# A change to a kernel

A Trainium2 kernel in raw Bass. Each change is traced through the code before it is run; then its result is given, and at the end why.

## The inputs

The reference program's inputs, by name, type and shape:

~~~text
x: float32 [3125, 256]
src: int32 [50000]
dst: int32 [50000]
edge_type_8: int32 [50000]
edge_weight: float32 [50000]
L0_gnn_weight: float32 [256, 256]
L0_gnn_bias: float32 [256]
L1_gnn_weight: float32 [8, 256, 256]
L1_gnn_bias: float32 [256]
~~~

## The kernel

This version passes the check below. Parts that the changes do not touch are left out, as marked.

~~~python
import concourse.bass as bass
from concourse import mybir
from contextlib import ExitStack
def gnn_kernel(nc, x, src, dst, etype, ew, w0, b0, w1, b1, out):
    f32, i32 = mybir.dt.float32, mybir.dt.int32
    bf16, f16, f32r = mybir.dt.bfloat16, mybir.dt.float16, mybir.dt.float32r
    ALU = mybir.AluOpType
    ACT = mybir.ActivationFunctionType
    ds = bass.ds
    P = 128
    N, D = x.shape
    E = src.shape[0]
    R = w1.shape[0]
    KC = D // P
    NB = -(-N // P)
    NFULL = N // P
    NREST = N - NFULL * P
    NP = NB * P
    EP = 125
    EC = E // EP
    CH = 2
    CCS = (200, 200, 110, 135, 155)
    NS = len(CCS)
    CC = max(CCS)
    G = 5
    OFF = [sum(CCS[0 if s < CH else CH:s]) for s in range(NS)]
    TGS = [-(-EP * c // P) for c in CCS]
    TS = [tg + NB - 1 for tg in TGS]
    T, TG = max(TS), max(TGS)
    MS = [sum(TS[:s]) for s in range(NS + 1)]
    GS = [sum(TGS[:s]) for s in range(NS + 1)]
    FR = 4
    SR = FR * G
# ... lines 34 to 38 left out
    RR = 32
    ENDING = 20
    assert EP * EC == E and sum(CCS[:CH]) == EC == sum(CCS[CH:])
    assert all(c % G == 0 and EP * c % P and tg % RF == 0 and t % LAG == 0 and P < t <= 2 * P and RR < tg < 256
# ... lines 43 to 50 left out
    def chain(m):
        return every(m) * NB
    def place_step(m, j):
        first, last = chain(m) + 24, TS[m] - ENDING + 2
        return first + j * (last - first) // (PAIRS - 1)
    TU = 5
    SG = 8
# ... lines 58 to 67 stand in the diff
    def begins(s, k):
        return EP * CCS[s] * k // (NB - 1 if last_apart(s) else NB)
    def ends(s, k):
        return TS[s] if k == NB - 1 else begins(s, k + 1) // P + k + 1
    ENDED = [ends(NS - 1, k) for k in range(NB)]
    READY = [ends(CH - 1, k) for k in range(NB)]
    NEED = [[t - min(k for k in range(NB) if t < ends(s, k)) for t in range(TS[s])] for s in range(NS)]
    assert all(0 <= b - a <= 1 for n in NEED for a, b in zip(n, n[1:])) and all(n[-1] == tg - 1 for n, tg in zip(NEED, TGS))
    RANK_UNIT = 32768
    Q = 32
    PARTS = ((0, RANK_UNIT), (Q, P), (2 * Q, 1))
# ... lines 79 to 85 stand in the diff
    KEY_LOW = 16
    table0 = nc.dram_tensor("table0", [NP, D], f32, kind="Internal").ap()
    table1 = nc.dram_tensor("table1", [R * NP, D], f32, kind="Internal").ap()
    tables = (table0, table1)
    scattered = nc.dram_tensor("scattered", [P * T, 2], f32, kind="Internal").ap()
    back_rows = scattered.rearrange("(p t) k -> p (t k)", p=P)
    def col0(s):
        return CP + sum(CCS[1:s]) if s else 0
    ctx = ExitStack()
    with ctx:
# ... lines 96 to 101 left out
        def sb_over(under, name, shape, dt, off=0):
            return nc.alloc_sbuf_tensor_at(name, shape, dt, offset=at[under] + off)
        def sem(name):
            return ctx.enter_context(nc.semaphore(name))
# ... lines 106 to 109 left out
        tape = sb("tape", [EP, 4 * Q], bf16)
        rank_w = sb("rank_w", [EP, EP], bf16)
        ident_q = sb("ident_q", [NB, KP])
        sel = sb("sel", [KP, NB], bf16)
        sel_w = sb("sel_w", [KP, NB, EP], bf16)
# ... lines 115 to 119 left out
        x_sb = sb_under("x_sb", [P, NB, D])
        x1_sb = sb("x1_sb", [P, NB, D])
        agg1 = x_sb
        st_sum = sb("st_sum", [P, NB])
        st_sq = sb("st_sq", [P, NB])
        st_mean = sb("st_mean", [P, NB])
# ... lines 126 to 128 left out
        bn6 = sb("bn6", [P, NB, 6])
        mv = sb("mv", [P, NB, 2])
# ... lines 131 to 133 left out
        w1_lo = sb_over("w1_sb", "w1_lo", [P, KC, R, D], f32r)
        src_i, dst_i, type_i = (sb(f"edge_i{k}", [EP, EC], i32) for k in range(3))
        ew_part = [sb_under(f"ew_part{k}", [EP, EC]) for k in range(3)]
        bucket = sb("bucket", [EP, CC], f16)
        hi16 = [sb(f"hi16_{k}", [EP, CC], f16) for k in range(2)]
        lo16 = [sb(f"lo16_{k}", [EP, CC], f16) for k in range(2)]
        hi32, lo32 = ([sb_over(f"ew_part{k}", f"{n}32_{k}", [EP, CC], f32, off=j * CC * 4) for k in range(2)]
                      for j, n in enumerate(("hi", "lo")))
        pos_t = [sb(f"pos_t{k}", [EP, CC]) for k in range(2)]
        pos_p = [sb(f"pos_p{k}", [EP, CC], f16) for k in range(2)]
        tmp_i = sb("tmp_i", [EP, CC], i32)
        dec = [sb(f"dec{k}", [P, T]) for k in range(4)]
        scratch = [d[0:EP, 0:CC] for d in dec]
# ... lines 147 to 150 left out
        pos_acc = sb("pos_acc", [EP, 2 * CC])
        mask = sb("mask", [EP, NB * CC], bf16)
# ... lines 153 to 177 left out
        at_tile = [sb(f"at_tile{k}", [P, 2, TG]) for k in range(2)]
        idx_T = sb("idx_T", [P, 2, P])
        oh_t = sb("oh_t", [EP, SR, T], bf16)
        oh_p = sb("oh_p", [EP, FR, P, G], f16)
        oh_f = [sb(f"oh_f{k}", [EP, FR, P, G], f16) for k in range(2)]
        idx = [sb(f"idx{k}", [P, T], i32) for k in range(2)]
        local = [sb(f"local{k}", [P, T]) for k in range(2)]
# ... lines 185 to 195 stand in the diff
        stage0 = sb_over("rows", "stage0", [P, 2, D], f32, off=(2 + 2 * TU) * D * 4)
        rest0 = (4 + 2 * TU) * D * 4
        pay = sb_over("rows", "pay", [EP, CQ, 2], f32, off=rest0)
        place = sb_over("rows", "place", [EP, CQ], i32, off=rest0 + -(-CQ * 8 // 32) * 32)
        assert rest0 + -(-CQ * 8 // 32) * 32 + CQ * 4 <= HELD * D * 4
        back = sb_over("x_sb", "back", [P, T, 2], f32)
        assert T * 8 <= 2 * D * 4
        rows1 = sb_over("w1_hi", "rows1", [P, RR, D], f32)
        assert RR * D * 4 == 2 * KC * R * D * 4 and at["w1_sb"] == at["w1_hi"] + KC * R * D * 4
        done = rows0[:, 0:NB, :]
        oh_m = sb("oh_m", [P, OR, P])
        oh_f0 = [sb_over("w1_hi" if k < 3 else "w1_sb", f"oh_f0_{k}", [EP, FR, P, G], f16 if k < 2 else bf16,
                         off=k % 3 * FR * P * G * 2) for k in range(5)]
        oh_p0 = sb_over("w1_sb", "oh_p0", [EP, FR, P, G], f16, off=2 * FR * P * G * 2)
        assert 3 * FR * P * G * 2 <= KC * R * D * 4
        stage1 = sb_over("x_sb", "stage1", [P, SG, 2 * D], f32)
# ... lines 212 to 218 stand in the diff
        def bank_h0(k):
            return bank[(5, 3)[k % 2]][:, 0:D].rearrange("p (k n) -> p k n", k=KC)
        def bank_t0(k):
            return bank[(4, 2)[k % 2]][:, 0:D]
        def ring_of(s):
            return (oh_p0, oh_f0) if s < CH else (oh_p, oh_f)
# ... lines 225 to 239 left out
        def place_bank(s, j):
            return (bank[2] if s == 0 and j % 2 else RANK)[0:EP, :]
# ... lines 242 to 251 left out
        s_ident = sem("s_ident")
        s_zero = sem("s_zero")
        s_zeroed = sem("s_zeroed")
        s_pay = sem("s_pay")
        s_scat = sem("s_scat")
        s_back = sem("s_back")
# ... lines 258 to 263 stand in the diff
        s_mask = sem("s_mask")
        s_first = sem("s_first")
        s_places = sem("s_places")
        s_min = sem("s_min")
        s_diag = sem("s_diag")
# ... lines 269 to 276 stand in the diff
        s_ended = sem("s_ended")
        s_tilerow = sem("s_tilerow")
        s_tileoff = sem("s_tileoff")
        s_positions = sem("s_positions")
        s_x1 = sem("s_x1")
        s_agginit = sem("s_agginit")
# ... lines 283 to 290 left out
        s_stats = [sem(f"s_stats{i}") for i in range(2)]
        s_std = [sem(f"s_std{i}") for i in range(2)]
        s_norm = [sem(f"s_norm{i}") for i in range(2)]
        s_h = [sem(f"s_h{i}") for i in range(2)]
# ... lines 295 to 302 left out
        s_stored1 = [sem(f"s_stored1_{u}") for u in range(SG)]
# ... lines 304 to 310 left out
        s_rows = [sem(f"s_rows{u}") for u in range(RR)]
# ... lines 312 to 318 left out
        def _(sp):
            def edges(a):
                return a.rearrange("(p c) -> p c", p=EP)
            sp.dma_start(dst_i[:, :], edges(dst)).then_inc(s_dst, 16)
            sp.dma_start(src_i[:, :], edges(src)).then_inc(s_edges, 16)
            sp.dma_start(type_i[:, :], edges(etype)).then_inc(s_edges, 16)
# ... lines 325 to 341 stand in the diff
                             w1[:, k * P:(k + 1) * P, :].rearrange("r p d -> p r d")).then_inc(s_w, 16)
            table1_rows = table1.rearrange("(r n) d -> n r d", r=R)
            sp.wait_ge(s_tileoff, CH)
            for k in range(NB):
                _, (row,) = nc.values_load_multi_w_load_instructions(
                    ready_row[0:1, k:k + 1], engines=[mybir.EngineType.SP], min_val=0, max_val=(NB - 1) * P,
                    skip_runtime_bounds_check_because="ready_row holds block numbers times P")
                for g in range(G1):
                    q = k * G1 + g
                    sp.wait_ge(s_bankfree, q + 1)
                    sp.dma_start(table1_rows[ds(row, P), 2 * g:2 * g + 2, :],
                                 stage1[:, q % SG, :].rearrange("p (r d) -> p r d", r=2)).then_inc(s_stored1[q % SG], 16)
            sp.wait_ge(s_tileoff, NS)
            for k in range(NB - 1):
                _, (row,) = nc.values_load_multi_w_load_instructions(
                    done_row[0:1, k:k + 1], engines=[mybir.EngineType.SP], min_val=0, max_val=(NB - 2) * P,
                    skip_runtime_bounds_check_because="done_row holds block numbers times P, the last block's last")
                sp.wait_ge(s_final, k + 1)
                sp.dma_start(out[ds(row, P), :], done[:, k, :]).then_inc(s_out, 16)
            sp.wait_ge(s_final, NB)
            sp.dma_start(out[NFULL * P:N, :], done[0:NREST, NB - 1, :]).then_inc(s_out, 16)
            sp.wait_ge(s_out, 16 * NB)
        @block.gpsimd
        def _(pool):
# ... lines 366 to 373 left out
            nc.gpsimd.memset(x_sb[:, NFULL, :], 0.0).then_inc(s_const, 1)
            nc.gpsimd.iota(iota_g16[:, :, :], pattern=[[1, P], [0, G]], base=0, channel_multiplier=0,
                           **allow).then_inc(s_const, 1)
            pool.wait_ge(s_zeroed, 32)
            pool.wait_ge(s_pay, 1)
            pool.nop(nofuse=True)
            for c in range(CQ):
                pool.indirect_dma_start(
                    out=scattered[:, :], out_offset=bass.IndirectOffsetOnAxis(ap=place[:, c:c + 1], axis=0),
# ... lines 383 to 389 stand in the diff
            def gathers(s, table):
                pool.wait_ge(s_index, s + 1)
                for t in range(TGS[s]):
                    g = GS[s] + t
                    if t % RF == 0:
                        before_t, m = t + RF - 1 - RR, s
# ... lines 396 to 400 left out
                    pool.indirect_dma_start(
                        out=ring_rows(s)[:, g % RR, :], out_offset=None, in_=table[:, :],
                        in_offset=bass.IndirectOffsetOnAxis(ap=idx[s % 2][:, t:t + 1], axis=0),
                    ).then_inc(s_rows[g % RR], 16)
            for s in range(CH):
                gathers(s, table0)
            for q in range(NB * G1 - SG, NB * G1):
                pool.wait_ge(s_stored1[q % SG], 16 * (q // SG + 1))
            for s in range(CH, NS):
                gathers(s, table1)
        @block.scalar
        def _(act):
# ... lines 413 to 436 stand in the diff
                act.wait_ge(s_ohp, group + (col0(s) // G + 1))
                if s == 0:
                    fields = ((4, ew_part[2]),) if cols >= MORE else ((3, ew_part[1]), (4, ew_part[2]))
                elif s < CH:
                    fields = ((2, ew_part[0]), (3, ew_part[1]), (4, ew_part[2]))
                else:
                    fields = ((0, hi32[s % 2]), (1, lo32[s % 2]))
                places, into = ring_of(s)
                for v in range(G):
                    for k, f in fields:
                        last = nc.scalar.activation(into[k][:, r, :, v], places[:, r, :, v], ACT.Copy,
                                                    scale=f[:, cols + v:cols + v + 1])
                    last.then_inc(s_fieldready, 1)
            act.wait_ge(s_norm[0], 1)
            act.wait_ge(s_ewpart, 1)
            def table0_part(c):
                for b in range(NB):
                    k = b % TU
                    if c == FIRST[b]:
                        if b >= TU:
                            act.wait_ge(s_tp[0], b - TU + 1)
                        nc.scalar.activation(h0[:, k, :], x_sb[:, b, :], ACT.Relu, bias=shift[:, b:b + 1],
                                             scale=rstd[:, b:b + 1]).then_inc(s_h[0], 1)
# ... lines 460 to 469 left out
            for c in range(FIRST[-1] + 25):
                if c < CP and c % G == 0:
                    scaled_fields(0, c // G, c // G % FR, c)
                table0_part(c)
            def sort_group(s, c):
                scaled_fields(s, c // G, c // G % FR, c + (OFF[s] if s < CH else 0))
# ... lines 476 to 482 stand in the diff
                nc.scalar.activation(w1_hi[:, k, :, :], w1_sb[:, k, :, :], ACT.Copy).then_inc(s_whi, 1)
            x1_flat = x1_sb[:, :, :].rearrange("p b d -> p (b d)")
            def table_part(t):
                for k in range(NB):
                    if t == READY[k] + 6:
                        act.wait_ge(s_stats[1], k + 1)
                        nc.scalar.activation(st_std[:, k:k + 1], mv[:, k, 1:2], ACT.Sqrt,
                                             bias=eps_t[:, 0:1]).then_inc(s_std[1], 1)
                    if t == READY[k] + 10:
                        _, (off,) = nc.values_load_multi_w_load_instructions(
# ... lines 493 to 496 left out
                        if k >= HR:
                            act.wait_ge(s_tp[1], k + 1 - HR)
                        nc.scalar.activation(h_ring[:, k % HR, :], x1_flat[:, ds(off, D)], ACT.Relu,
                                             bias=shift[:, k:k + 1], scale=rstd[:, k:k + 1]).then_inc(s_h[1], 1)
                    if t == READY[k] + 15:
                        act.wait_ge(s_tp[1], k + 1)
                        if k >= HR:
                            act.wait_ge(s_mm[1], (k + 1 - HR) * G1)
                        nc.scalar.activation(hT_hi[:, k % HR, :, :], transposed, ACT.Copy).then_inc(s_hT[1], 1)
                    for g in range(G1):
                        if t == READY[k] + 21 + 2 * g:
                            q = k * G1 + g
                            act.wait_ge(s_mm[1], q + 1)
                            if q >= SG:
                                act.wait_ge(s_stored1[q % SG], 16 * (q // SG))
                            nc.scalar.activation(stage1[:, q % SG, :], table_bank(q)[:, :],
# ... lines 513 to 519 left out
            for q in range(NB * G1 - SG, NB * G1):
                act.wait_ge(s_stored1[q % SG], 16 * (q // SG + 1))
# ... lines 522 to 526 left out
        def _(dve):
            steps = [0]
            def step(ins):
                steps[0] += 1
                ins.then_inc(s_dve, 1)
                dve.wait_ge(s_dve, steps[0])
# ... lines 533 to 537 left out
            V.tensor_scalar(tape[:, :], iota_q16[0:EP, :, :].rearrange("p a q -> p (a q)"), float(NB - 1), None,
                            ALU.is_equal)
            V.scalar_tensor_tensor(rank_w[:, :], ident[0:EP, 0:EP], -OTHER, before[0:EP, 0:EP], ALU.mult, ALU.add)
            for at_p, _ in PARTS:
                last = V.tensor_scalar(sel[at_p:at_p + Q, :], iota_t16[at_p:at_p + Q, 0:NB], float(at_p),
                                       part[at_p:at_p + Q, 0:1], ALU.add, ALU.is_equal)
            step(last)
            for at_p, unit in PARTS[:2]:
                last = V.tensor_scalar(sel[at_p:at_p + Q, :], sel[at_p:at_p + Q, :], float(unit), None, ALU.mult)
            step(last)
# ... lines 548 to 552 left out
            def buckets(s):
                node = dst_i if s < CH else src_i
                step(V.tensor_scalar(own(tmp_i, s), chunk(node, s), 7, None, ALU.logical_shift_right))
                step(V.tensor_copy(own(bucket, s), own(tmp_i, s)))
            def keys(s):
                node, other = (dst_i, src_i) if s < CH else (src_i, dst_i)
                hi, lo = (hi16, lo16) if s < CH else (hi32, lo32)
# ... lines 560 to 564 left out
                if s >= CH:
                    step(V.tensor_copy(as_f, chunk(type_i, s)))
                    step(V.scalar_tensor_tensor(row_f, as_f, float(NP), row_f, ALU.mult, ALU.add))
# ... lines 568 to 570 left out
                step(V.scalar_tensor_tensor(as_f, key_hi, -float(KEY_LOW), row_f, ALU.mult, ALU.add))
                step(V.tensor_scalar(own(hi[s % 2], s), key_hi, 1.0, None, ALU.add))
                step(V.scalar_tensor_tensor(own(lo[s % 2], s), as_f, float(P), key_lo, ALU.mult, ALU.add))
# ... lines 574 to 577 left out
            def masks(s, b):
                V.tensor_scalar(mask[:, b * CCS[s]:(b + 1) * CCS[s]], own(bucket, s), iota_p[0:EP, b:b + 1], None,
                                ALU.is_equal).then_inc(s_mask, 1)
            def count_ahead(s, piece=None):
# ... lines 582 to 584 left out
                if piece in (None, 1):
                    step(V.tensor_tensor_scan(own(ahead, s), own(in_column, s), own(in_column, s), 0.0, ALU.add, ALU.max))
            def counts(s):
                return ahead[0:NB, CCS[s] - 1:CCS[s]]
            def first_places(s, piece=None):
                n = CCS[s]
                if piece in (None, 0):
                    step(V.scalar_tensor_tensor(own(first_i, s), own(ahead, s), col_first[:, 0:1], own(in_column, s),
                                                ALU.add, ALU.subtract))
# ... lines 594 to 602 left out
            def take_places(s, j):
                dve.wait_ge(s_places, j + (s * PAIRS + 1))
                dve.wait_ge(s_min, j + s * PAIRS)
                acc = first_half(s) if j == PAIRS - 1 else both_halves(s)
                V.tensor_tensor(acc, acc, place_bank(s, j)[:, 0:CCS[s] if j == PAIRS - 1 else 2 * CCS[s]],
                                ALU.min).then_inc(s_min, 1)
            def block_edges(s, piece=None):
                count_ahead(s, piece)
                if piece in (None, 2):
                    V.tensor_scalar(diag[:, :], ident_q[:, :], counts(s), None, ALU.mult).then_inc(s_diag, 1)
            def rank_chain(s, u):
# ... lines 614 to 621 left out
                if u in (21, 22):
                    step_tiles(s, u - 21)
            def order_keys(s, piece=None):
                if piece in (None, 0):
                    late = 2.0 ** 20 if last_apart(s) else 0.0
                    iota_q = iota_q16[0:NB, 0:3, :].rearrange("p a q -> p (a q)")
                    V.tensor_scalar(order_row[:, :], iota_q, float(NB - 1), late, ALU.is_equal, ALU.mult)
                    step(V.tensor_scalar(order_col[:, :], part[0:NB, :], float(NB - 1), late, ALU.is_equal, ALU.mult))
                    V.tensor_tensor(order_row[:, :], order_row[:, :], iota_q, ALU.add)
                    step(V.tensor_tensor(order_col[:, :], order_col[:, :], part[0:NB, :], ALU.add))
                if piece in (None, 1):
                    dve.wait_ge(s_keyrow, s + 1)
                    V.scalar_tensor_tensor(key_row[:, :], RANK[0:NB, 208:208 + KP], 32.0, order_row[:, :], ALU.mult, ALU.add)
                    step(V.scalar_tensor_tensor(key_col[:, :], counts(s), 32.0, order_col[:, :],
                                                ALU.mult, ALU.add))
                    step(V.tensor_scalar(fewer[:, :], key_row[:, :], key_col[:, 0:1], None, ALU.is_gt))
                    V.tensor_scalar(lie_before[:, :], fewer[:, :], counts(s), None, ALU.mult).then_inc(s_fewer, 1)
            def begin_blocks(s, piece=None):
                if piece in (None, 0):
# ... lines 641 to 643 left out
                    step(V.scalar_tensor_tensor(col_first[:, :], col_rank[:, :], float(RANK_UNIT), column(0),
                                                ALU.mult, ALU.add))
                if piece in (None, 1, 2, 3):
                    first_places(s, None if piece is None else piece - 1)
                if piece in (None, 4):
                    step(V.tensor_tensor(begin_end[:, 1:2], begin_end[:, 0:1], counts(s), ALU.add))
# ... lines 650 to 652 left out
                if piece in (None, 5):
                    V.tensor_tensor(col_start[0:NB, :], begin_end[:, 0:1], col_rank[0:NB, :], ALU.add)
                    V.scalar_tensor_tensor(col_end[0:NB, :], begin_end[:, 1:2], 1.0, col_rank[0:NB, :], ALU.add, ALU.add)
# ... lines 656 to 659 left out
            def step_tiles(s, piece=None):
                k, n_steps = s % 3, TS[s]
                if piece in (None, 0):
                    dve.wait_ge(s_tilerow, s + 1)
                    V.tensor_scalar(tile_off[k][:, 0:n_steps], RANK[0:1, 0:n_steps], -float(D), float((NB - 1) * D), ALU.mult, ALU.min)
                    V.tensor_tensor(step_tile[:, 0:n_steps], iota_t16[0:1, 0:n_steps], RANK[0:1, T:T + n_steps], ALU.add)
                    for h in range(2):
                        n = steps_of(s, h)
                        last = V.tensor_scalar(tile_col[0:n, h:h + 1], RANK[0:n, 2 * T + h:2 * T + h + 1], part[0:n, 0:1],
                                               float(h * P), ALU.add, ALU.add)
                    if s in (CH - 1, NS - 1):
                        row, off = (done_row, done_off) if s == NS - 1 else (ready_row, ready_off)
                        V.tensor_scalar(row[:, :], RANK[0:1, 448:448 + NB], float(P), None, ALU.mult)
                        V.tensor_scalar(off[:, :], RANK[0:1, 448:448 + NB], float(D), None, ALU.mult)
                    step(last)
                if piece in (None, 1):
                    step(V.tensor_scalar(slot_off[k][:, 0:n_steps], step_tile[:, 0:n_steps], float(GS[s]), None, ALU.add))
                    for h in range(2):
                        n = steps_of(s, h)
                        V.tensor_scalar(at_tile[s % 2][0:n, h, 0:TGS[s]], iota_t16[0:n, 0:TGS[s]], tile_col[0:n, h:h + 1], None,
                                        ALU.is_equal)
                    step(V.tensor_scalar(slot_off[k][:, 0:n_steps], slot_off[k][:, 0:n_steps], RR - 1, D.bit_length() - 1,
                                         ALU.bitwise_and, ALU.logical_shift_left))
                    V.sem_inc(s_tileoff, 1)
            def positions(s):
                dve.wait_ge(s_min, (s + 1) * PAIRS)
# ... lines 686 to 690 left out
                step(V.tensor_scalar(as_i, as_f, OTHER, None, ALU.add))
# ... lines 692 to 695 left out
                V.tensor_tensor(own(pos_t[s % 2], s), tile_f, rank_f, ALU.add)
# ... lines 697 to 699 left out
            group_of = [EP, P, G]
            def over_places(a, c):
                return a[:, c:c + G].rearrange("p (m g) -> p m g", m=1).broadcast_to(group_of)
            def sort_fields(s, c, group, r):
                places, into = ring_of(s)
                dve.wait_ge(s_sortfree, c + (G + col0(s)))
                V.tensor_tensor(places[:, r, :, :], iota_g16[0:EP, :, :], over_places(pos_p[s % 2], c),
                                ALU.is_equal).then_inc(s_ohp, 1)
                if s < CH:
                    dve.wait_ge(s_ohp, group + col0(s) // G + 1)
                    V.tensor_tensor(into[0][:, r, :, :], places[:, r, :, :], over_places(hi16[s % 2], c), ALU.mult)
                    V.tensor_tensor(into[1][:, r, :, :], places[:, r, :, :], over_places(lo16[s % 2], c), ALU.mult)
                if s == 0:
                    V.tensor_tensor(into[2][:, r, :, :], places[:, r, :, :], over_places(ew16[0], c), ALU.mult)
                    if c >= MORE:
                        V.tensor_tensor(into[3][:, r, :, :], places[:, r, :, :], over_places(ew16[1], c), ALU.mult)
            def sort_tile(s, c):
                V.tensor_scalar(oh_t[:, c % SR, 0:TS[s]], iota_t16[0:EP, 0:TS[s]], pos_t[s % 2][:, c:c + 1], None,
# ... lines 718 to 720 left out
            def decode_index(s):
# ... lines 722 to 726 left out
                step(V.scalar_tensor_tensor(dec_f, dec_g, float(KEY_LOW * P), sorted_field(s, 1), ALU.mult, ALU.add))
                if s == 0:
                    dve.wait_ge(s_back, 16)
                    step(V.tensor_tensor(dec_f, dec_f, back[:, :, 0], ALU.add))
                step(V.tensor_copy(dec_i, dec_f))
                step(V.tensor_scalar(dec_j, dec_i, 7, None, ALU.logical_shift_right))
                V.tensor_scalar(steps_wide(idx[q], s).bitcast(f32), dec_j, -float(KEY_LOW), 0.0, ALU.add,
                                ALU.max).then_inc(s_idxstep, 1)
            def turn_index(s):
                dve.wait_ge(s_idxturned, s + 1)
                for h in range(2):
                    last = V.tensor_copy(idx_T[0:steps_of(s, h), h, :], index_steps(s, h))
                last.then_inc(s_idxT, 1)
# ... lines 740 to 742 left out
            def decode_local(s):
# ... lines 744 to 749 left out
                step(V.tensor_scalar(dec_g, dec_f, 0.0, -2.0 * P, ALU.is_equal, ALU.mult))
                step(V.tensor_tensor(at, at, dec_g, ALU.add))
                if s < CH:
                    step(V.tensor_copy(dec_g, sorted_field(s, 2)))
                    step(V.tensor_tensor(dec_g, dec_g, sorted_field(s, 3), ALU.add))
                    step(V.tensor_tensor(weight, dec_g, sorted_field(s, 4), ALU.add))
                if s == 0:
                    step(V.tensor_tensor(weight, weight, back[:, :, 1], ALU.add))
                V.sem_inc(s_decoded, 1)
            def one_hot(s, t):
                slot = (MS[s] + t) % OR
                if s < CH:
                    V.tensor_scalar(oh_m[:, slot, :], iota_p[:, :], local[s % 2][:, t:t + 1],
                                    ew_s[s % 2][:, t:t + 1], ALU.is_equal, ALU.mult).then_inc(s_ohm, 1)
# ... lines 764 to 766 left out
            def offsets(s, t):
                _, got = nc.values_load_multi_w_load_instructions(
                    tile_off[s % 3][0:1, t:t + LAG], engines=[mybir.EngineType.DVE], min_val=0,
                    max_val=(NB - 1) * D, skip_runtime_bounds_check_because="step_tiles() clamps them")
                return got
            def accumulate(s, off, t):
                acc = (x1_sb if s < CH else agg1)[:, :, :].rearrange("p b d -> p (b d)")
                dve.wait_ge(s_acc, MS[s] + t + 1)
                V.tensor_tensor(acc[:, ds(off, D)], acc[:, ds(off, D)], message_bank(s, t), ALU.add).then_inc(s_acc, 1)
# ... lines 776 to 808 left out
            def rank_side(m, t):
                s, gap = m + 2, every(m)
                if t % gap == 1 and t // gap < NB:
                    masks(s, t // gap)
                if chain(m) <= t < chain(m) + 23:
                    rank_chain(s, t - chain(m))
                for j in range(PAIRS):
# ... lines 816 to 835 left out
            def phase(m):
                if m + 2 < NS:
                    buckets(m + 2)
# ... lines 839 to 843 left out
            buckets(0)
            for b in range(NB):
                masks(0, b)
# ... lines 847 to 853 left out
            for j in range(PAIRS):
                take_places(0, j)
            positions(0)
            scattered_cols = slice(CP, CCS[0])
            V.tensor_copy(pay[:, :, 1], ew_f[:, scattered_cols])
            V.scalar_tensor_tensor(pay[:, :, 0], hi16[0][:, scattered_cols], float(KEY_LOW * P),
                                   lo16[0][:, scattered_cols], ALU.mult, ALU.add)
            V.scalar_tensor_tensor(place[:, :], pos_p[0][:, scattered_cols], float(T), pos_t[0][:, scattered_cols],
                                   ALU.mult, ALU.add).then_inc(s_pay, 1)
            step(V.tensor_copy(ew16[0][:, :], ew_f[:, :]))
            V.tensor_copy(ew_part[0][:, :], ew16[0][:, :])
            step(V.tensor_tensor(ew_f[:, :], ew_f[:, :], ew16[0][:, :], ALU.subtract))
# ... lines 866 to 890 stand in the diff
                    order_keys(1)
                if c == 52:
                    begin_blocks(1)
                if c == 62:
# ... lines 895 to 911 stand in the diff
            decode_local(0)
            for u in range(AH):
# ... lines 914 to 920 stand in the diff
                if t in (4, 8):
                    k = t // 4 - 1
                    dve.wait_ge(s_whi, k + 1)
                    V.tensor_tensor(w1_lo[:, k, :, :], w1_sb[:, k, :, :], w1_hi[:, k, :, :].bitcast(f32),
                                    ALU.subtract).then_inc(s_wlo, 1)
                for k in range(NB):
                    if t == READY[k] + LAG:
                        _, (off,) = nc.values_load_multi_w_load_instructions(
                            ready_off[0:1, k:k + 1], engines=[mybir.EngineType.DVE], min_val=0,
# ... lines 930 to 935 stand in the diff
                        V.bn_aggr(mv[:, k, :], bn6[:, k, :]).then_inc(s_stats[1], 1)
                    if t == READY[k] + LAG + 6:
                        dve.wait_ge(s_std[1], k + 1)
                        V.reciprocal(rstd[:, k:k + 1], st_std[:, k:k + 1]).then_inc(s_recip, 1)
                    if t == READY[k] + LAG + 7:
                        dve.wait_ge(s_recip, k + 1)
                        V.scalar_tensor_tensor(shift[:, k:k + 1], mv[:, k, 0:1], -1.0, rstd[:, k:k + 1],
                                               ALU.mult, ALU.mult).then_inc(s_norm[1], 1)
                    if t == READY[k] + 19:
                        dve.wait_ge(s_hT[1], k + 1)
                        if k >= HR:
# ... lines 947 to 952 stand in the diff
            for t in range(TS[1], TS[1] + TAIL):
                table_part(t)
                if t == TS[1] + 7:
                    keys(CH + 1)
                if t == TS[1] + 11:
                    positions(CH + 1)
            for q in range(NB * G1 - SG, NB * G1):
                dve.wait_ge(s_stored1[q % SG], 16 * (q // SG + 1))
# ... lines 961 to 966 left out
            def output(t):
# ... lines 968 to 971 left out
                if k < NB - 1:
                    _, (off,) = nc.values_load_multi_w_load_instructions(
                        done_off[0:1, k:k + 1], engines=[mybir.EngineType.DVE], min_val=0, max_val=(NB - 1) * D,
                        skip_runtime_bounds_check_because="done_off holds block numbers times D")
                    got, own = agg_flat[:, ds(off, D)], x1_flat[:, ds(off, D)]
                else:
                    got, own = agg1[:, k, :], x1_sb[:, k, :]
                V.scalar_tensor_tensor(done[:, k, :], got, 0.0, own, ALU.max, ALU.add).then_inc(s_final, 1)
# ... lines 980 to 982 left out
        def _(pe):
            TE = nc.tensor
            pe.sem_inc(s_sortfree, SR)
            def count_block(s, b):
                if b == 0 and s:
                    pe.wait_ge(s_min, s * PAIRS)
                    pe.wait_ge(s_tileoff, s)
                pe.wait_ge(s_mask, s * NB + b + 1)
                last = TE.matmul(totals(s), tape[:, NB - 1 - b:NB - 1 - b + KP], mask[:, b * CCS[s]:(b + 1) * CCS[s]],
                                 start=(b == 0), stop=(b == NB - 1))
                if b == NB - 1:
                    last.then_inc(s_total, 1)
# ... lines 995 to 1003 left out
            def spread_places(s, j):
# ... lines 1005 to 1012 left out
                if j >= ahead_of:
                    pe.wait_ge(s_min, s * PAIRS + j + 1 - ahead_of)
# ... lines 1015 to 1017 left out
                for n, b in enumerate(bs):
                    last = TE.matmul(into[:, n * n_cols:(n + 1) * n_cols], sel_w[:, b, :], first16[:, 0:n_cols],
                                     start=False, stop=(n == len(bs) - 1))
                last.then_inc(s_places, 1)
            def step_tiles(s):
                pe.wait_ge(s_ended, s + 1)
                kw = dict(start=True, stop=True)
                TE.matmul(RANK[0:1, 0:TS[s]], part[0:NB, 0:1], ended[:, 0:TS[s]], **kw)
                TE.matmul(RANK[0:1, T:T + TS[s]], col_rank[0:NB, 0:1], ended[:, 0:TS[s]], **kw)
                for h in range(2):
                    n = steps_of(s, h)
                    TE.matmul(RANK[0:n, 2 * T + h:2 * T + h + 1], ended[:, h * P:h * P + n], col_rank[0:NB, 0:1], **kw)
                TE.matmul(RANK[0:1, 448:448 + NB], part[0:NB, 0:1], at_rank[:, :], **kw).then_inc(s_tilerow, 1)
            def turn_index(s):
                pe.wait_ge(s_idxstep, s + 1)
                steps = idx[s % 2][:, :].bitcast(f32)
                for h in range(2):
                    last = TE.transpose(index_steps(s, h), steps[:, h * P:h * P + steps_of(s, h)], ident[:, :])
                last.then_inc(s_idxturned, 1)
            def tile_index(s):
                pe.wait_ge(s_idxT, s + 1)
                for h in range(2):
                    n = steps_of(s, h)
                    last = TE.matmul(index_tiles(s), idx_T[0:n, h, :], at_tile[s % 2][0:n, h, 0:TGS[s]],
                                     start=(h == 0), stop=(h == 1))
                last.then_inc(s_idxtile, 1)
            def sort_edges(s, kind):
                for k in range(0, NSF[s], 2):
                    w = TS[s] * min(2, NSF[s] - k)
                    last = TE.matmul(bank[SB[k // 2]][:, 0:w], zeros16[0:EP, 0:P], zeros16[0:EP, 0:w],
                                     start=(kind == "open"), stop=(kind == "close"))
                if kind == "close":
                    last.then_inc(s_sorted, 1)
            def sort_column(s, c):
# ... lines 1052 to 1054 left out
                for k in range(NSF[s]):
                    last = TE.matmul(sorted_field(s, k), fields[k][:, c // G % FR, :, c % G], oh_t[:, c % SR, 0:TS[s]],
                                     start=False, stop=False)
                last.then_inc(s_sortfree, 1)
            rows_flat = [ring_rows(s)[:, :, :].rearrange("p r d -> p (r d)") for s in range(NS)]
            def slots(s, t):
                _, got = nc.values_load_multi_w_load_instructions(
                    slot_off[s % 3][0:1, t:t + LAG], engines=[mybir.EngineType.PE], min_val=0,
                    max_val=(RR - 1) * D, skip_runtime_bounds_check_because="step_tiles() masks them")
                return got
            def step_message(m, t, slot):
                pe.wait_ge(s_ohm, MS[m] + t + 1)
                if t == 0 or NEED[m][t] > NEED[m][t - 1]:
                    g = GS[m] + NEED[m][t]
                    pe.wait_ge(s_rows[g % RR], 16 * (g // RR + 1))
                if t % 2 == 0 and MS[m] + t >= message_ring(m, t):
                    pe.wait_ge(s_acc, MS[m] + t + 3 - message_ring(m, t))
                TE.matmul(message_bank(m, t), oh_m[:, (MS[m] + t) % OR, :], rows_flat[m][:, ds(slot, D)],
# ... lines 1073 to 1098 left out
            def ranks(m, t):
                s, gap = m + 2, every(m)
                if t % gap == gap - 1 and t // gap < NB:
                    count_block(s, t // gap)
# ... lines 1103 to 1106 left out
                if t == chain(m) + 18:
                    step_tiles(s)
                for j in range(PAIRS):
# ... lines 1110 to 1112 left out
            for b in range(NB):
                count_block(0, b)
            key_rows(0)
            begin_blocks(0)
            for j in range(PAIRS):
# ... lines 1118 to 1122 left out
            step_tiles(0)
            def table0_part(c):
                for b in range(NB):
                    if c == FIRST[b] + 4:
                        pe.wait_ge(s_h[0], b + 1)
                        if b > 1:
                            pe.wait_ge(s_hT[0], b - 1)
                        for j in range(KC):
                            last = TE.transpose(bank_h0(b)[:, j, :], h0[:, b % TU, j * P:(j + 1) * P], ident[:, :])
                        last.then_inc(s_tp[0], 1)
                    if c == FIRST[b] + 15:
                        pe.wait_ge(s_hT[0], b + 1)
                        if b > 1:
                            pe.wait_ge(s_staged, b - 1)
                        for j in range(KC):
                            last = TE.matmul(bank_t0(b), hT0[:, b % TU, j, :], w0_sb[:, j, :],
                                             start=(j == 0), stop=(j == KC - 1))
                        last.then_inc(s_mm[0], 1)
# ... lines 1141 to 1148 stand in the diff
                    begin_blocks(1)
                if c == 54:
                    step_tiles(1)
                if c >= 66 and (c - 66) % 4 == 0 and (c - 66) // 4 < PAIRS:
                    spread_places(1, (c - 66) // 4)
            for c in range(CP, FIRST[-1] + 16):
                table0_part(c)
# ... lines 1156 to 1159 left out
            def table_part(t):
                for k in range(NB):
                    if t == READY[k] + 13:
                        pe.wait_ge(s_h[1], k + 1)
                        if k:
                            pe.wait_ge(s_hlo, k)
                        for j in range(KC):
                            last = TE.transpose(transposed[:, j, :], h_ring[:, k % HR, j * P:(j + 1) * P], ident[:, :])
                        last.then_inc(s_tp[1], 1)
                    half = t - READY[k] - 18
                    if 0 <= half < G1 * KC:
# ... lines 1171 to 1176 left out
                        for v, (h, w) in enumerate(((hT_hi, w1_hi), (hT_hi, w1_lo), (hT_lo, w1_hi))):
                            last = TE.matmul(table_bank(q)[:, :], h[:, k % HR, j, :],
                                             w[:, j, 2 * g:2 * g + 2, :].rearrange("p r d -> p (r d)"),
                                             start=(j + v == 0), stop=(j == KC - 1 and v == 2))
                        if j == KC - 1:
                            last.then_inc(s_mm[1], 1)
# ... lines 1183 to 1191 left out
def kernel(**inputs):
# ... lines 1193 to 1202 left out
    for i, (shape, dtype) in enumerate(_OUTS):
# ... lines 1204 to 1208 left out
~~~

## The check

Each version is built for the chip and then run in the instruction-level simulator with its race detector on. The run must end, and the outputs must be finite and agree with the reference within bounds. A version can fail by a data race, a semaphore race, a deadlock, NaN or inf, wrong values, a read of memory that it has not written, or a refusal by the build. The simulator fills memory that was never written with NaN and refuses most reads of bytes that still belong to an earlier tile.

## Change 1, to the kernel above

~~~diff
--- before.py
+++ after.py
@@ -58,10 +58,10 @@
     HR = 2
     TAIL = 28
     G1 = R // 2
-    CP = 125
+    CP = 130
     CQ = CCS[0] - CP
     FIRST = [b * 9 // 2 for b in range(NB)]
-    MORE = 75
+    MORE = 45
     assert CP % G == 0 and MORE % G == 0 and FIRST[-1] < CP and NB == TU * TU
     def last_apart(s):
         return s == NS - 1
@@ -79,7 +79,7 @@
     KP = 3 * Q
     OTHER = 2.0 ** 20
     PAIRS = (NB + 1) // 2
-    HEAD = 18
+    XP = ((0, 6), (6, 12), (12, 18), (18, NFULL))
     HELD = 20
     NSF = (5, 5, 2, 2, 2)
     EPS = 1e-5
@@ -185,11 +185,10 @@
         ew_s = [sb(f"ew_s{k}", [P, T]) for k in range(2)]
         rows0 = sb_under("rows", [P, RR, D])
         before = sb_over("rows", "before", [P, P], f32, off=HELD * D * 4)
-        bias0 = sb_over("rows", "bias0", [P, D], f32, off=HELD * D * 4 + P * 4)
-        past_bias = HELD * D * 4 + P * 4 + D * 4
-        ew_f = sb_over("rows", "ew_f", [EP, EC], f32, off=past_bias)
-        ew16 = [sb_over("rows", f"ew16_{k}", [EP, EC], bf16, off=past_bias + EC * 4 + k * EC * 2) for k in range(2)]
-        assert past_bias + EC * 8 <= RR * D * 4
+        past = HELD * D * 4 + P * 4
+        ew_f = sb_over("rows", "ew_f", [EP, EC], f32, off=past)
+        ew16 = [sb_over("rows", f"ew16_{k}", [EP, EC], bf16, off=past + EC * 4 + k * EC * 2) for k in range(2)]
+        assert past + EC * 8 <= RR * D * 4
         w0_sb = sb_over("rows", "w0_sb", [P, KC, D], f32)
         h0 = sb_over("rows", "h0", [P, TU, D], f32, off=2 * D * 4)
         hT0 = sb_over("rows", "hT0", [P, TU, KC, P], f32, off=(2 + TU) * D * 4)
@@ -212,7 +211,8 @@
         h_ring = sb_over("x_sb", "h_ring", [P, HR, D], f32, off=SG * 2 * D * 4)
         hT_hi = sb_over("x_sb", "hT_hi", [P, HR, KC, P], f32r, off=(SG * 2 + HR) * D * 4)
         hT_lo = sb_over("x_sb", "hT_lo", [P, HR, KC, P], f32r, off=(SG * 2 + 2 * HR) * D * 4)
-        assert (SG * 2 + 3 * HR) * D * 4 <= NB * D * 4
+        bias0 = sb_over("x_sb", "bias0", [P, D], f32, off=(SG * 2 + 3 * HR) * D * 4)
+        assert (SG * 2 + 3 * HR + 1) * D * 4 <= NB * D * 4
         bank = [ctx.enter_context(nc.psum_tensor(f"bank{i}", [P, 512], f32)) for i in range(8)]
         SB = (0, 1, 6)
         RANK = bank[7]
@@ -258,6 +258,7 @@
         s_dst = sem("s_dst")
         s_edges = sem("s_edges")
         s_x = sem("s_x")
+        s_xpart = [sem(f"s_xpart{k}") for k in range(len(XP))]
         s_w = sem("s_w")
         s_bias = sem("s_bias")
         s_dve = sem("s_dve")
@@ -269,8 +270,7 @@
         s_keyrow = sem("s_keyrow")
         s_selected = sem("s_selected")
         s_selw = sem("s_selw")
-        s_headstats = sem("s_headstats")
-        s_bn = sem("s_bn")
+        s_biased = sem("s_biased")
         s_total = sem("s_total")
         s_fewer = sem("s_fewer")
         s_ordered = sem("s_ordered")
@@ -325,17 +325,22 @@
             sp.dma_start(ew_f[:, :], edges(ew)).then_inc(s_edges, 16)
             sp.wait_ge(s_const, 2)
             sp.dma_start(x_sb[0:NREST, NFULL, :], x[NFULL * P:N, :]).then_inc(s_x, 16)
-            sp.dma_start(x_sb[:, 0:NFULL, :],
-                         x[0:NFULL * P, :].rearrange("(b p) d -> p b d", p=P)).then_inc(s_x, 16)
+            x_blocks = x[0:NFULL * P, :].rearrange("(b p) d -> p b d", p=P)
+            for k, (lo, hi) in enumerate(XP):
+                sp.dma_start(x_sb[:, lo:hi, :], x_blocks[:, lo:hi, :]).then_inc(s_xpart[k], 16)
             sp.dma_start(w0_sb[:, :, :], w0.rearrange("(k p) d -> p k d", p=P)).then_inc(s_w, 16)
-            sp.dma_start(bias0[:, :], b0.partition_broadcast(P)).then_inc(s_bias, 16)
             sp.dma_start(bias1[:, :], b1.partition_broadcast(P)).then_inc(s_bias, 16)
             sp.wait_ge(s_zero, 1)
             for k in range(2):
                 sp.dma_start(back_rows[:, k * T:(k + 1) * T], zeros16[:, :].bitcast(f32)).then_inc(s_zeroed, 16)
+            sp.wait_ge(s_stats[0], 2 * NB)
+            sp.dma_start(x1_sb[0:NREST, NFULL, :], x[NFULL * P:N, :]).then_inc(s_x1, 16)
+            sp.dma_start(x1_sb[:, 0:NFULL, :], x_blocks).then_inc(s_x1, 16)
             for b in range(NB):
                 sp.wait_ge(s_staged, b + 1)
                 sp.dma_start(table0[b * P:(b + 1) * P, :], stage0[:, b % 2, :]).then_inc(s_stored0[b % 2], 16)
+            sp.wait_ge(s_h[0], NB)
+            sp.dma_start(bias0[:, :], b0.partition_broadcast(P)).then_inc(s_bias, 16)
             sp.wait_ge(s_sorted, CH)
             for k in range(KC):
                 sp.dma_start(w1_sb[:, k, :, :],
@@ -383,7 +388,6 @@
                     in_=pay[:, c, :], in_offset=None).then_inc(s_scat, 16)
             pool.wait_ge(s_scat, 16 * CQ)
             pool.wait_ge(s_h[0], 2)
-            pool.wait_ge(s_x1, 2)
             pool.dma_start(back[:, :, :].rearrange("p t k -> p (t k)"), back_rows).then_inc(s_back, 16)
             for k in range(2):
                 pool.wait_ge(s_stored0[k], (NB + 1 - k) // 2 * 16)
@@ -413,24 +417,25 @@
             act.wait_ge(s_selected, 1)
             nc.scalar.activation(sel_w[:, :, :], sel[:, :].rearrange("p (b e) -> p b e", e=1).broadcast_to([KP, NB, EP]),
                                  ACT.Copy).then_inc(s_selw, 1)
-            act.wait_ge(s_x, 32)
             act.wait_ge(s_const, 2)
             def mean(b):
-                nc.scalar.activation(x1_sb[:, ds(b, 1), :], x_sb[:, ds(b, 1), :], ACT.Identity, scale=-1.0 / D,
-                                     accum_out=st_mean[:, ds(b, 1)]).then_inc(s_stats[0], 1)
+                nc.scalar.activation(x1_sb[:, b, :], x_sb[:, b, :], ACT.Identity, scale=-1.0 / D,
+                                     accum_out=st_mean[:, b:b + 1]).then_inc(s_stats[0], 1)
             def deviation(b):
-                nc.scalar.activation(x1_sb[:, ds(b, 1), :], x_sb[:, ds(b, 1), :], ACT.Square,
-                                     bias=st_mean[:, ds(b, 1)],
-                                     accum_out=st_sq[:, ds(b, 1)]).then_inc(s_stats[0], 1)
-            mean(0)
-            with act.Fori(1, HEAD) as b:
-                mean(b)
-            act.wait_ge(s_stats[0], HEAD)
-            deviation(0)
-            with act.Fori(1, HEAD) as b:
-                deviation(b)
-            act.wait_ge(s_stats[0], 2 * HEAD)
-            act.wait_ge(s_headstats, 1)
+                nc.scalar.activation(x1_sb[:, b, :], x_sb[:, b, :], ACT.Square, bias=st_mean[:, b:b + 1],
+                                     accum_out=st_sq[:, b:b + 1]).then_inc(s_stats[0], 1)
+            act.wait_ge(s_x, 16)
+            mean(NFULL)
+            act.wait_ge(s_stats[0], 1)
+            deviation(NFULL)
+            for k, (lo, hi) in enumerate(XP):
+                act.wait_ge(s_xpart[k], 16)
+                for b in range(lo, hi):
+                    mean(b)
+                act.wait_ge(s_stats[0], 2 + lo + hi)
+                for b in range(lo, hi):
+                    deviation(b)
+            act.wait_ge(s_stats[0], 2 * NB)
             nc.scalar.activation(st_std[:, :], st_sq[:, :], ACT.Sqrt, bias=eps_t[:, 0:1],
                                  scale=1.0 / D).then_inc(s_std[0], 1)
             def scaled_fields(s, group, r, cols):
@@ -476,7 +481,6 @@
             def phase(m):
                 for c in range(0, CCS[m + 1], G):
                     sort_group(m + 1, c)
-            act.wait_ge(s_x1, NB)
             phase(0)
             act.wait_ge(s_w, 16 * (1 + KC))
             for k in range(KC):
@@ -866,25 +870,17 @@
             step(V.tensor_copy(ew16[1][:, :], ew_f[:, :]))
             V.tensor_copy(ew_part[1][:, :], ew16[1][:, :])
             V.tensor_tensor(ew_part[2][:, :], ew_f[:, :], ew16[1][:, :], ALU.subtract).then_inc(s_ewpart, 1)
-            dve.wait_ge(s_x, 32)
-            for b in range(HEAD, NB):
-                V.bn_stats(bn6[:, b, :], x_sb[:, b, :]).then_inc(s_bn, 1)
-            for b in range(HEAD, NB):
-                dve.wait_ge(s_bn, b - HEAD + 1)
-                last = V.bn_aggr(mv[:, b, :], bn6[:, b, :])
-            step(last)
-            V.tensor_scalar(st_mean[:, HEAD:NB], mv[:, HEAD:NB, 0], -1.0, None, ALU.mult)
-            V.tensor_scalar(st_sq[:, HEAD:NB], mv[:, HEAD:NB, 1], float(D), None, ALU.mult).then_inc(s_headstats, 1)
             dve.wait_ge(s_std[0], 1)
             step(V.reciprocal(rstd[:, :], st_std[:, :]))
             step(V.tensor_tensor(shift[:, :], st_mean[:, :], rstd[:, :], ALU.mult))
             V.sem_inc(s_norm[0], 1)
-            def init_block(b):
-                V.tensor_tensor(x1_sb[:, ds(b, 1), :], x_sb[:, ds(b, 1), :],
-                                bias0[:, :].rearrange("p (b d) -> p b d", b=1), ALU.add).then_inc(s_x1, 1)
             def rank_part(c):
-                if c < NB:
-                    masks(1, c)
+                if c == 1:
+                    step_tiles(0)
+                if c == 2:
+                    buckets(1)
+                if 3 <= c < 3 + NB:
+                    masks(1, c - 3)
                 if c == 32:
                     block_edges(1)
                 if c == 42:
@@ -895,17 +891,12 @@
                     step_tiles(1)
                 if c >= 74 and (c - 74) % 4 == 0:
                     take_places(1, (c - 74) // 4)
-            step_tiles(0)
-            buckets(1)
-            dve.wait_ge(s_bias, 32)
             dve.wait_ge(s_const, 3)
             for c in range(CP):
                 if c % G == 0:
                     sort_fields(0, c, c // G, c // G % FR)
                 sort_tile(0, c)
                 rank_part(c)
-                if c % 5 == 4:
-                    init_block(c // 5)
             decode_index(0)
             turn_index(0)
             tile_index(0)
@@ -914,7 +905,7 @@
                 one_hot(0, u)
             keys(1)
             positions(1)
-            dve.wait_ge(s_x1, NB)
+            dve.wait_ge(s_x1, 32)
             phase(0)
             x1_flat = x1_sb[:, :, :].rearrange("p b d -> p (b d)")
             def table_part(t):
@@ -930,6 +921,9 @@
                             max_val=(NB - 1) * D,
                             skip_runtime_bounds_check_because="ready_off holds block numbers times D")
                         dve.wait_ge(s_acc, MS[1] + READY[k] + 1)
+                        V.tensor_tensor(x1_flat[:, ds(off, D)], x1_flat[:, ds(off, D)], bias0[:, :],
+                                        ALU.add).then_inc(s_biased, 1)
+                        dve.wait_ge(s_biased, k + 1)
                         V.bn_stats(bn6[:, k, :], x1_flat[:, ds(off, D)]).then_inc(s_agg, 1)
                     if t == READY[k] + LAG + 1:
                         dve.wait_ge(s_agg, k + 1)
@@ -947,6 +941,7 @@
                             dve.wait_ge(s_mm[1], (k + 1 - HR) * G1)
                         V.tensor_tensor(hT_lo[:, k % HR, :, :], transposed, hT_hi[:, k % HR, :, :].bitcast(f32),
                                         ALU.subtract).then_inc(s_hlo, 1)
+            dve.wait_ge(s_bias, 32)
             buckets(CH + 1)
             steps_of_phase(1, side=both_sides(1), after=table_part)
             last_sums(1)
@@ -1141,8 +1136,8 @@
             for c in range(CP):
                 sort_column(0, c)
                 table0_part(c)
-                if c < NB:
-                    count_block(1, c)
+                if 4 <= c < 4 + NB:
+                    count_block(1, c - 4)
                 if c == 33:
                     key_rows(1)
                 if c == 44:
~~~

### Trace

1. The diff in order.
 - CP 125→130, MORE 75→45; CQ goes 75→70. HEAD is replaced by XP, four block ranges.
 - bias0 moves from "rows" to "x_sb" at (SG*2+3*HR)*D*4; ew_f and ew16 move down by D*4 in "rows".
 - Semaphores: s_xpart[4] and s_biased are new; s_headstats and s_bn go.
 - SP: x arrives in four parts; x1_sb is loaded from x after s_stats[0] reaches 2*NB; bias0 is loaded after s_h[0] reaches NB.
 - Pool: the wait on s_x1 before the `back` load goes.
 - ACT: mean and deviation run over all blocks, unrolled; the wait on s_x1 goes.
 - DVE: the bn head and init_block go; step_tiles(0), buckets(1) and masks(1) shift; s_x1 wait becomes 32; the bias add sits in table_part; s_bias wait 32 moves before phase 1.
 - PE: count_block(1) runs at c-4.

2. Constants. NB == TU*TU = 25, so NFULL is 24 with NREST positive (x_sb[:, NFULL] is memset). XP covers 0..24. CP % G = 130 % 5 = 0, MORE % G = 0. FIRST[-1] = 24*9//2 = 108 < 130. CQ = 70. col0(s) = CP + sums; col0(1)=130, divisible by 5. OFF, MS and GS do not use CP.

3. Does the CP loop feed `range(FIRST[-1] + 25)` = 133 on ACT? `if c < CP and c % G == 0` covers c=125, the new 26th group. PE: `range(CP, FIRST[-1]+16)` = range(130,124) is empty. PE's last table0 event is c = 108+15 = 123 < 130, inside the first loop. It was already 125 > 124 before. That closes.

4. MORE = 45. ACT takes both low fields for cols < 45, and only field 4 from 45 on; DVE multiplies field 3 itself for c >= 45. Field 3 on ACT uses ew_part[1], on DVE ew16[1]; both hold the same values. The two conditions are complementary: ACT's `cols` is c in table0 and DVE's is c. The write of into[3] by both engines is guarded by s_sortfree on DVE, and ACT by s_ohp of that group. PE's wait for into[3] made by DVE is in left-out lines 1052-1054; that wait had to cover c >= 75 before and the diff leaves it unchanged. If it used a DVE semaphore such as sort_tile's increment after sort_fields, it covers c >= 45 equally. ACT slot reuse: at group 9 (c=45), slot 1, last written by ACT at group 5; DVE's s_sortfree wait for c+5+0 = 50, with SR=20 initially added, means 30 columns sorted, so group 5 (25..29) was consumed. Consumption implies ACT finished. Good.

5. DRAM scatter: columns CP..199 go to pay and place with CQ=70. `rest0 = (4+2*TU)*D*4 = 14*D*4`; smaller CQ fits. The scatter targets `place` computed as p*T+t, unaffected.

6. ew_f and ew16 at past = 20*D*4 + 512. `before` occupies 20*D*4..+512. HELD=20 rows; w0 (2 rows if KC=2), h0 2..7, hT0 7..12, stage0 12..14, pay/place 14..20. Is D = 256? h0 offset 2*D*4 after w0 of KC*D*4 suggests KC=2, D=256. No overlap arises. rows0 is RR=32 rows, 12 rows*1024=12288 bytes; 512+EC*8=3200+512 with EC=400. Gather into rows0 begins after the ew reads? EC: sum(CCS[:2])=400, yes. ew_f's last reads precede s_ewpart, while ew16 is read to c=129 by sort_fields of s=0 on DVE. The gathers wait for s_index ≥ 1, which follows decode_index(0) after the loop. Closed.

7. bias0 in x_sb. Blocks: SG*2 = 16, 3*HR = 6, so row 22; 23 <= 25 holds. Who uses x_sb row 22 at that time? Block 22 of x is read by ACT's h0 Relu (b=22), and all reads complete once s_h[0] = NB. mean and deviation read earlier, ahead of s_stats = 50. Is s_h[0] incremented by NB exactly? One per block, yes, and ACT is in order. So bias0's write waits for the last reader. `back` is x_sb rows 0-1 (T*8 <= 2*D*4). stage1 rows 0-15, h_ring 16-17, hT_hi 18-19, hT_lo 20-21. bias0 at row 22 is disjoint.

8. agg1 = x_sb is initialised later for phases CH on: s_agginit. It would overwrite row 22 in x_sb. Its lines (961-966 left out) stand after table_part and the s_stored1 waits, on the DVE or ACT (522-526). bias0's last reader is DVE's add for k=24 in table_part. If ACT initialises agg1, it waits on s_stored1 of all last q, which follow s_mm, s_h[1], s_norm[1], and thus the DVE bias add of k=24. If on DVE, the s_stored1 wait does the same. All 25 bias adds precede s_norm[1] ≥ 25 → h → mm → stored. Ordered.

9. x1_sb. ACT writes x1_sb as junk in mean and deviation, 25 each, 50 increments on s_stats[0]. SP waits 2*NB = 50, then DMAs x into x1_sb. Deviation junk over mean junk is one engine, in order, and also waited: for part k the wait is 2+lo+hi. k=0: 2 + 6 = 8: means done so far = 2 (NFULL) + 6 = 8. k=1: 2+12 (first part both) + 6 = 20 = 2+6+12. k=2: 2+24+6=32 = 2+12+18. k=3: 2+36+6=44 = 2+18+24. Final 50. All exact.

10. Is block NFULL correct? memset zeroes x_sb[:, NFULL], then SP DMAs NREST rows after s_const ≥ 2, s_x 16. ACT waits s_x 16 and s_const 2. s_const order: the memset is one of increments; `wait_ge(s_const,2)` was used before for the same. Then in x1_sb the DMA covers only rows 0:NREST of block NFULL; rows NREST..127 keep ACT's junk: written by Square: (0 + mean)^2 with mean 0 → 0. So those rows are 0, finite. They feed bn and table1 padding rows, never indexed; bias is added. Before, they held x(0)+bias. With deviation output for zero rows: mean accum 0, square 0. Finite.

11. s_x1 = 32 on DVE: two DMAs of 16 and wait for the full total; no partial wait. Does another user of s_x1 exist? PE or ACT in left-out lines would be unchanged by the diff; the printed ones are removed. accumulate in phase 0 runs on DVE after that wait. h0's Relu reads x_sb on ACT, which has waited all parts.

12. SP deadlock: SP waits s_stats[0] 50 before table0 stores. ACT's statistics need x parts, const, s_selected and s_selw, which DVE/PE supply from the start of sorting; none needs a later SP DMA, since b1, zero DMA precede. zeroed is earlier than the wait. s_zero comes from an engine's memset. SP's w0 DMA is before. Then s_staged per block; then s_h[0] 25, already implied. Then s_sorted CH. bias0 needs no more. The DVE wait s_bias 32 stands before phase 1: bias1 and bias0 both. Final-phase readers of bias1 ran with s_bias earlier; fine.

13. `w0_sb` in rows is loaded as before. Is `before` or ew_f overwritten by anything? Not by another engine before its last read; the gathers come later.

14. Pool: `back` load to x_sb rows 0-1 waits s_h[0] ≥ 2, so h0 for blocks 0 and 1 have read. The removed s_x1 ≥ 2 guarded init_block's reads, now gone. The new x1 DMA reads DRAM x, not x_sb. ACT's stats reads are earlier in ACT order: s_h[0]=2 follows s_norm[0], which needs all s_stats. Good. DVE reading `back` waits s_back. The race detector for x_sb: the removed bn_stats reads are gone as well.

15. stage1/h_ring writes to x_sb in table_part: ACT wrote after its own reads; previously ACT waited s_x1 NB for init_block. ACT's Relu into h_ring at rows 16-17 overwrites x_sb that ACT itself read; PE's transposes wait for s_h[0] and ACT has waited for their s_tp[0]. `back` in rows 0-1 is read by DVE in decode_local(0); stage1 writes by ACT at READY[0]+21 of phase 1, far after; chained by s_mm[1] → s_h[1] → s_norm[1] → DVE. Bias0 DMA vs DVE reads: waited.

16. DVE rank_part shift: step_tiles(0) at c=1, buckets(1) at c=2, masks(1,b) at c=3..27, all before block_edges at 32. PE count_block(1, b) at c=4..28, key_rows at 33. count_block b=0 waits s_min 13 and s_tileoff ≥ 1. step_tiles(0) does sem_inc s_tileoff at c=1 on DVE. DVE c=1 needs s_sortfree: SR=20 preloaded; no wait on PE beyond. PE sort_column(0,4) needs DVE's sort_tile(4). PE at c=4 needs mask 26: DVE at c=3. Fine. Mask buffer: masks(1) overwrite masks(0) read by PE, finished by s_places/s_min. RANK bank: step_tiles(0) reads RANK on DVE at c=1 after s_tilerow; PE's next RANK write is count_block(1) (totals) guarded by s_tileoff 1. The sem_inc after `step` waits, so reads are complete. buckets(1) writes `bucket`, tmp_i; positions(0) used tmp possibly, same engine with step waits. `pos_t[0]` not touched. step_tiles(0) writes at_tile[0], used by PE tile_index(0) after loop. at_tile writes are followed by a waited step.

17. Does the s_dve step wait at c=1 disturb anything? Same engine queue; increments in order.

18. The bias add in table_part: `wait s_acc MS[1]+READY[k]+1`: reads x1 at off after accumulations of block k end; DVE then adds bias, increments s_biased, waits k+1, then bn_stats. Is the s_acc count enough for READY[k] steps? It was used for bn_stats before. But do later accumulates touch the same block? Accumulates after READY write other blocks. Off from `ready_off` gives values below NB*D; block written exactly once. The offsets are bounded by `min((NB-1)*D)`; values stay in range. The race: ACT's h Relu reads after s_norm. The final output uses x1 with bias added via residual, same as before. Layer 0's statistics are from x without bias; same as before.

19. `off` register: V.tensor_tensor in place with both SBUF inputs, fp32, starting partition 0 all; legal. `x1_flat[:, ds(off,D)]` used twice in a row as before in accumulate. The two dynamic operands are exact aliases.

20. s_bias: bias1 +16 at start, bias0 +16 late. A wait 32 needs both. Any ACT or DVE wait on s_bias 16 elsewhere is not printed. The s_bias 32 wait sits after phase 0 on DVE; SP's bias0 is issued after s_h[0]=25, with no dependence on DVE phase 0. SP's later wait s_sorted CH. No cycle. s_x1: x1 DMA reaches 32 independent of DVE.

21. SBUF space: bias0 is overlaid, none added. Semaphores: +4+1 −2 = +3 (s_biased, four s_xpart, minus s_headstats, s_bn). The total cannot be formed from printed lines: s_rows 32, s_stored1 8, many others.

22. st_sum, mv for layer 0: mean and sq come from ACT for all blocks: st_mean = -mean, st_sq sum of (x-mean)^2; std = sqrt(sq/D+eps). shift = st_mean*rstd. Correct. DVE's read of st_mean after s_std[0] 1, which ACT did after s_stats 50. Ordered.

23. Forecast. The riskiest new access is bias0 in row 22 of x_sb, closed by `sp.wait_ge(s_h[0], NB)`; next is the x1_sb load, closed by s_stats[0] ≥ 50 and s_x1 ≥ 32. The unseen wait in sort_column for DVE-made field 3 is the remaining doubt. No fault follows from printed lines, so a pass is expected.

Verdict before the run: it passes the check (chance of passing: 79 in 100).

### Result

The version deadlocked.

~~~text
DeadlockException: Deadlock detected!
simulate(): machine quiescent with 27 timeline(s) still parked — deadlock:
  core 0 I-1279: parked on SemWait { wait: SyncWait { sync_type: semaphore, id: 141, ant_name: Some("s_index"), wait_mode: sem_ge_imm, wait_value: Some(1), wait_reg: None }, receive_overhead_ns: 8 }
  core 0 I-151: parked on SemWait { wait: SyncWait { sync_type: semaphore, id: 140, ant_name: Some("s_sorted"), wait_mode: sem_ge_imm, wait_value: Some(2), wait_reg: None }, receive_overhead_ns: 0 }
  core 0 I-19885: parked on SemWait { wait: SyncWait { sync_type: semaphore, id: 137, ant_name: Some("s_sortready"), wait_mode: sem_ge_imm, wait_value: Some(128), wait_reg: None }, receive_overhead_ns: 29 }
  core 0 I-4478: parked on SemWait { wait: SyncWait { sync_type: semaphore, id: 135, ant_name: Some("s_ohp"), wait_mode: sem_ge_imm, wait_value: Some(27), wait_reg: None }, receive_overhead_ns: 8 }
[cut]
~~~

## Trying a fix

The scalar engine lacks `s_ohp` 27: `col0(1) // G + 1`, the first group of sort 1. The tensor engine lacks `s_sortready` 128, likely column 127 of sort 0. Pool and SP wait further downstream. The vector engine's line is not in the shown part, the rest being cut, but its code fits a stop after column 126. There `rank_part(126)` meets `(c - 74) % 4 == 0` and calls `take_places(1, 13)`, which waits for `s_places` 13 + 13 + 1 = 27. `PAIRS` is 13, and `spread_places` is bounded by `(c - 66) // 4 < PAIRS`, so only 26 arrive. With CP = 125 the last call was at c = 122, j = 12; `CP = 130` exposed the missing bound. A repair must end the calls at j = 12, keeping the new CP.

~~~diff
--- before.py
+++ after.py
@@ -890,5 +890,5 @@
                 if c == 62:
                     step_tiles(1)
-                if c >= 74 and (c - 74) % 4 == 0:
+                if c >= 74 and (c - 74) % 4 == 0 and (c - 74) // 4 < PAIRS:
                     take_places(1, (c - 74) // 4)
             dve.wait_ge(s_const, 3)
~~~

The calls now stop at c = 122, so `s_places` and `s_min` both end at 26 and `positions(1)` finds its count. The vector engine goes on to column 129 and releases the other waits. The patch takes no space and no semaphore. The remaining risk is a fault that the stop hid: the late `bias0` load over `x_sb`, the in-place bias add, or a left-out wait tied to the old loading. The printed orderings of these hold, so a pass is likely. Chance of passing: 85 in 100.

The patched version passed the check.

The pass confirms that the fourteenth call was the fault and that no second fault in the simulator lay behind it; the patched version was not run on a chip. The bound cures the fault, adds no ordering and gives up no part of the change. The forecast's "both end at 26" holds only up to `positions(1)`: later chunks raise both counts further.

## Why change 1 failed

A wait for at least a count can end only if enough increments are issued without needing the waiting engine to go on. Before the change the trip count alone kept this call within `PAIRS`, since the loop ended at c = 124. A chip would hang too: the later pairs that could raise the count come after PE work that needs DVE's columns 127 to 129. The Trainium skill's page on debugging hangs names unsatisfiable semaphore waits as a usual cause.

The trace in hindsight. No step visited `take_places(1, (c - 74) // 4)`. Step 3 followed the longer CP loop on ACT and through PE's table0 events, found them in range and closed with "That closes." Step 16 took up DVE's `rank_part` but stopped at `block_edges` at 32, although the diff's context prints the `c >= 74` line. The assumption was that raising CP changes only work indexed by columns. Running the added trips, c = 125 to 129, through every branch of `rank_part`, and setting its condition beside the bounded twin on PE, would have shown the extra call.

Step 12 walked SP's waits as far as "Then s_sorted CH." without asking whether both chunks get sorted; that rests on DVE finishing chunk 0, which it does not. Step 20's "No cycle" concerns the bias0 and x1_sb loads and stands. Three side remarks are wrong, though none bears on the stop: ACT itself raises `s_selw`, which step 12 credits to DVE or PE; the x1_sb load is not "independent of DVE" as step 20 says, because ACT's statistics come after it has read `sel`, which DVE makes; and step 16's "no wait on PE beyond" leaves out the wait on `s_tilerow` in `step_tiles(0)` at c = 1, which PE satisfies before its column loop. The counts in steps 9 and 11 stand. The doubt left in step 23, DVE-made field 3, was not the cause: the patched version passes with those lines as they were. Its sentence that no fault follows from printed lines is false, since `PAIRS`, `take_places` and the conditions on both engines are printed.

To carry over. When a change lengthens a loop, run the added trips through every branch keyed on the loop variable, on each engine. A periodic condition with no upper bound may have been bounded only by the old trip count.
